# Per-bank broadcasts interleaved inside contractions, a four-deep product ring and reworked waits

A Trainium2 kernel in raw Bass, reviewed for correctness before it was run.

## The reference

~~~python
import numpy as np
import jax
import jax.numpy as jnp
def _softmax(x, axis=-1):
    return jax.nn.softmax(x, axis=axis)
def _gelu(x):
    return jax.nn.gelu(x, approximate=True)
def _silu(x):
    return jax.nn.silu(x)
def _sigmoid(x):
    return jax.nn.sigmoid(x)
def _layernorm(x, axis=-1, eps=1e-05):
    m = jnp.mean(x, axis=axis, keepdims=True)
    v = jnp.var(x, axis=axis, keepdims=True)
    return (x - m) / jnp.sqrt(v + eps)
def _scatter_add(tgt, idx, src, axis=0):
    return tgt.at[idx].add(src)
def _segment_sum(src, seg, n):
    return jax.ops.segment_sum(src, seg, n)
kernel_name = 'mk_rec_standalone_d1_rec_r8_418a83'
def setup_inputs(seed: int=0):
    np.random.seed(seed)
    _w = jnp.asarray
    def _rec_inputs():
        import jax
        import jax.numpy as jnp
        _rk = jax.random.key(seed)
        r_x = 8.71811e-05 + 1.00005 * jax.random.normal(jax.random.fold_in(_rk, 1), (2048, 39, 16), jnp.float32)
        return r_x
    r_x = _rec_inputs()
    def _L0_rec_setup():
        import jax, jax.numpy as jnp
        import numpy as np
        B, F, D = (1024, 39, 16)
        HIDDEN = [128, 128, 128]
        def _cin(x, Ws, bs):
            F0 = x.shape[1]
            h = x
            outs = []
            n = len(Ws)
            for i, (W, b) in enumerate(zip(Ws, bs)):
                L = W.shape[-1]
                Fk = h.shape[1]
                Wr = W.reshape(F0, Fk, L)
                z = jnp.einsum('bfd,bgd->bfgd', x, h)
                cur = jax.nn.relu(jnp.einsum('bfgd,fgl->bld', z, Wr) + b[None, :, None])
                if i != n - 1:
                    h = cur[:, :L // 2]
                    direct = cur[:, L // 2:]
                else:
                    direct = cur
                outs.append(direct)
            return jnp.concatenate(outs, axis=1).sum(-1)
        key = jax.random.key(seed)
        ks = jax.random.split(key, 8)
        x = jax.random.normal(ks[0], (B, F, D), dtype=jnp.float32)
        field_nums = [F]
        Ws, bs = ([], [])
        for i, L in enumerate(HIDDEN):
            fan_in = field_nums[0] * field_nums[-1]
            lim = np.sqrt(6.0 / fan_in)
            Ws.append(jax.random.uniform(ks[1 + i], (fan_in, L), jnp.float32, -lim, lim))
            bs.append(jnp.zeros((L,), jnp.float32))
            field_nums.append(L // 2)
        return {'x': x, 'W0': Ws[0], 'W1': Ws[1], 'W2': Ws[2], 'b0': bs[0], 'b1': bs[1], 'b2': bs[2]}
    _L0_rec_all = _L0_rec_setup()
    _L0_rec_in = {k: v for k, v in _L0_rec_all.items() if k in ('W0', 'W1', 'W2', 'b0', 'b1', 'b2')}
    del _L0_rec_all
    return {'r_x': r_x, 'L0_rec_W0': _L0_rec_in['W0'], 'L0_rec_W1': _L0_rec_in['W1'], 'L0_rec_W2': _L0_rec_in['W2'], 'L0_rec_b0': _L0_rec_in['b0'], 'L0_rec_b1': _L0_rec_in['b1'], 'L0_rec_b2': _L0_rec_in['b2']}
def reference(r_x, L0_rec_W0, L0_rec_W1, L0_rec_W2, L0_rec_b0, L0_rec_b1, L0_rec_b2):
    import jax
    import jax.numpy as jnp
    def _L0_rec_ref(x, W0, W1, W2, b0, b1, b2):
        import jax, jax.numpy as jnp
        import numpy as np
        B, F, D = (1024, 39, 16)
        HIDDEN = [128, 128, 128]
        def _cin(x, Ws, bs):
            F0 = x.shape[1]
            h = x
            outs = []
            n = len(Ws)
            for i, (W, b) in enumerate(zip(Ws, bs)):
                L = W.shape[-1]
                Fk = h.shape[1]
                Wr = W.reshape(F0, Fk, L)
                z = jnp.einsum('bfd,bgd->bfgd', x, h)
                cur = jax.nn.relu(jnp.einsum('bfgd,fgl->bld', z, Wr) + b[None, :, None])
                if i != n - 1:
                    h = cur[:, :L // 2]
                    direct = cur[:, L // 2:]
                else:
                    direct = cur
                outs.append(direct)
            return jnp.concatenate(outs, axis=1).sum(-1)
        return _cin(x, [W0, W1, W2], [b0, b1, b2])
    y = _L0_rec_ref(r_x, L0_rec_W0, L0_rec_W1, L0_rec_W2, L0_rec_b0, L0_rec_b1, L0_rec_b2)
    return y
_drawn_inputs = setup_inputs
def setup_inputs(seed=0):
    import zlib
    import numpy as np
    out = dict(_drawn_inputs(seed))
    spreads = {'L0_rec_b0': (0.0, 0.1), 'L0_rec_b1': (0.0, 0.1), 'L0_rec_b2': (0.0, 0.1)}
    factors = {}
    for name, (base, spread) in spreads.items():
        noise = np.random.default_rng([zlib.crc32(name.encode()), seed]).standard_normal(out[name].shape)
        drawn = base * np.exp(spread * noise) if base else spread * noise
        out[name] = jnp.asarray(drawn.astype(out[name].dtype))
    for name, factor in factors.items():
        out[name] = (out[name] * factor).astype(out[name].dtype)
    return out
~~~

## The kernel before

This version passed the check below.

~~~python
import concourse.bass as bass
from concourse import mybir
from contextlib import ExitStack
F = 39
D = 16
B = 2048
L = 128
H = L // 2
NCOL = 512
BB = NCOL // D
NBLK = B // BB
KS = 3
P0 = KS * F
T0 = 7
K0_LAST = (20 - KS * (T0 - 1)) * F
T1 = (F + 1) // 2
XP = 64 + F
G0, G1 = 4, T1 // 2
SLOTS = list(range(2 * G1 + G0))
S_L0, S_L2 = G1, G1 + G0
LAST_SLOTS = [s for s in SLOTS if not S_L0 <= s < S_L2]
FIRST_SLOTS = [s for s in SLOTS if S_L0 <= s < S_L2]
RING = 6
SUB_DVE = [2, 5, 8, 12, 15, 18, 21]
SUB_POOL = [1, 3, 4, 6, 7, 9, 11, 13, 16, 17, 19, 20, 22, 23]
SPLIT = sorted(SUB_DVE + SUB_POOL)
WHOLE = [s for s in SLOTS if s not in SPLIT and not S_L0 <= s < S_L2]
NBC = G0 + G1
BC_AFTER = [4, 5, 6, 7] + [12 + j for j in range(G1)]
SUB_LAG = 2
EVAC_AFTER = [7, 15, 16, 17, 18, 19, 20, 21, 22, 23, 23]
ACT_RELU_L2_AT, ACT_X_AT, ACT_RELU_L1_AT, ACT_RELU_L0_AT = 3, 9, 13, 17
DVE_SUM_L2_AT, DVE_SUM_L1_AT = 6, 18
POOL_X_AT = 11
def executed(slots, c, s):
    first = len([p for p in slots if p in FIRST_SLOTS])
    upto = len([p for p in slots if p <= s])
    if isinstance(c, int) and c == -1:
        return len([p for p in slots if p in FIRST_SLOTS and p <= s])
    skipped = first if isinstance(c, int) and c == NBLK - 1 and s >= S_L2 else 0
    return c * len(slots) + (first + upto - skipped)
def place(s, last):
    return (len(FIRST_SLOTS) + s - (G0 if last and s >= S_L2 else 0)) % RING
def tiles_of(s):
    if s < S_L0:
        return [2 * s, 2 * s + 1]
    if s < S_L2:
        g = s - S_L0
        return [0] if g == 0 else [2 * g - 1, 2 * g]
    return [2 * (s - S_L2), 2 * (s - S_L2) + 1]
def build(nc, x_t, w0a_d, w0b_d, w1_d, w2_d, eye_d, b0_d, b1_d, b2_d, y_d):
    fp32 = mybir.dt.float32
    f32r = mybir.dt.float32r
    ALU = mybir.AluOpType
    ACT = mybir.ActivationFunctionType
    AX = mybir.AxisListType
    with ExitStack() as ctx:
        def sb(name, shape, dt=fp32):
            return ctx.enter_context(nc.sbuf_tensor(name, shape, dt))
        def sem(name):
            return ctx.enter_context(nc.semaphore(name))
        w0_f = sb("w0_f", [P0, T0, L])
        w12_f = sb("w12_f", [128, len(WHOLE), 2, L])
        w_h = [sb("w0_h", [P0, T0, L], f32r), sb("w1_h", [128, T1, L], f32r), sb("w2_h", [128, T1, L], f32r)]
        w_l = [sb("w0_l", [P0, T0, L], f32r), sb("w1_l", [128, T1, L], f32r), sb("w2_l", [128, T1, L], f32r)]
        eye = sb("eye", [XP, 2 * F + 1])
        pick0 = sb("pick0", [XP, T0 + 1, P0], f32r)
        pick1 = sb("pick1", [XP, T1, 128], f32r)
        bias = sb("bias", [128, 3])
        x_in = sb("x_in", [XP, 2, NCOL])
        x_split = sb("x_split", [XP, 2, NCOL], f32r)
        x_rep = sb("x_rep", [P0, NCOL])
        x_bc = sb("x_bc", [128, T1, NCOL])
        stage = x_bc[:, :, :].rearrange("p t n -> p (t n)")
        at0, at1, at2 = (T1 - 12) * NCOL, (T1 - 10) * NCOL, (T1 - 5) * NCOL
        w0_mirror = stage[0:P0, at0:at0 + T0 * L].rearrange("p (t l) -> p t l", l=L)
        w_full = [w0_f[:, :, :],
                  stage[:, at1:at1 + T1 * L].rearrange("p (t l) -> p t l", l=L),
                  stage[:, at2:at2 + T1 * L].rearrange("p (t l) -> p t l", l=L)]
        z = sb("z", [128, RING, 2, NCOL])
        z_h = sb("z_h", [128, RING, 2, NCOL], f32r)
        z_l = sb("z_l", [128, RING, 2, NCOL], f32r)
        direct01 = sb("direct01", [128, 2, NCOL])
        direct2 = sb("direct2", [128, NCOL])
        y_sum = sb("y_sum", [128, 2, 2, BB])
        acc = [ctx.enter_context(nc.psum_tensor(f"acc{i}", [128, NCOL], fp32)) for i in range(2)]
        h = [ctx.enter_context(nc.psum_tensor(f"h{i}", [128, NCOL], fp32)) for i in range(2)]
        bc = ctx.enter_context(nc.psum_tensor("bc", [128, 2, NCOL], fp32))
        z_psum = ctx.enter_context(nc.psum_tensor("z_psum", [128, 2, NCOL], fp32))
        w0_loaded, w1_loaded, w2_loaded = sem("w0_loaded"), sem("w1_loaded"), sem("w2_loaded")
        w12_whole_loaded, eye_loaded, bias_loaded = sem("w12_whole_loaded"), sem("eye_loaded"), sem("bias_loaded")
        x_cleared = sem("x_cleared")
        w0_summed = sem("w0_summed")
        w_high = sem("w_high")
        w_low = sem("w_low")
        picks_made = sem("picks_made")
        x_loaded = [sem("x_loaded_even"), sem("x_loaded_odd")]
        x_high = sem("x_high")
        x_low = sem("x_low")
        spread = sem("spread")
        evacuated = sem("evacuated")
        h_ready = sem("h_ready")
        acc_drained = sem("acc_drained")
        z_made = sem("z_made")
        zh_made = sem("zh_made")
        zl_dve = sem("zl_dve")
        zl_pool = sem("zl_pool")
        contracted = sem("contracted")
        summed = sem("summed")
        y_stored = [sem("y_stored_even"), sem("y_stored_odd")]
        block = ctx.enter_context(nc.Block())
        def z_of(s, last):
            return z_psum[:, :, :] if s in SUB_DVE else z[:, place(s, last), :, :]
        def load_x(eng, b, par, used):
            if used:
                eng.wait_ge(x_low, b - 1)
            src = x_t[:, bass.ds(b * NCOL, NCOL)]
            eng.dma_start(x_in[0:F, par, :], src).then_inc(x_loaded[par], 16)
            eng.dma_start(x_in[64:XP, par, :], src).then_inc(x_loaded[par], 16)
        def store_y(eng, c, par):
            eng.wait_ge(summed, 2 * c + 2)
            dst = y_d[:, :, bass.ds(c * BB, BB)].rearrange("a p b -> p a b")
            eng.dma_start(dst, y_sum[:, par, :, :]).then_inc(y_stored[par], 16)
        @block.sync
        def _(sp):
            sp.dma_start(eye[:, :], eye_d).then_inc(eye_loaded, 16)
            sp.wait_ge(x_cleared, 1)
            load_x(sp, 0, 0, False)
            load_x(sp, 1, 1, False)
            sp.dma_start(w_full[1], w1_d).then_inc(w1_loaded, 16)
            for n, s in enumerate(WHOLE):
                w_d, t = (w1_d if s < S_L0 else w2_d), tiles_of(s)[0]
                sp.dma_start(w12_f[:, n, :, :], w_d[:, t:t + 2, :]).then_inc(w12_whole_loaded, 16)
            sp.dma_start(w_full[2], w2_d).then_inc(w2_loaded, 16)
            def pair(c, last=False):
                for par in range(2):
                    if not last:
                        load_x(sp, c + par + 2, par, True)
                    store_y(sp, c + par, par)
            with sp.Fori(0, NBLK // 2 - 1) as i:
                pair(2 * i)
            pair(NBLK - 2, last=True)
            sp.wait_ge(y_stored[0], 16 * (NBLK // 2))
            sp.wait_ge(y_stored[1], 16 * (NBLK // 2))
        def pe_spread(pe, k, c, par, free):
            if k == 0:
                pe.wait_ge(x_low, c + 2)
            if k == 0 and free == "loop":
                pe.wait_ge(evacuated, (c + 1) * (G1 + 1))
            if k == 1:
                pe.wait_ge(evacuated, (c + 1) * (G1 + 1) + 1)
            if 1 <= k <= G0:
                pe.wait_ge(z_made, executed(SLOTS, c, S_L0 + k - 1))
            if k > G0:
                pe.wait_ge(evacuated, (c + 1) * (G1 + 1) + 1 + k - G0)
            xs = x_split[:, par, :]
            if k == 0:
                for a in range(2):
                    last = nc.tensor.matmul(bc[0:P0, a, :], pick0[:, a, :], xs, start=True, stop=True)
            elif k < G0:
                for a, t in enumerate(tiles_of(S_L0 + k)):
                    last = nc.tensor.matmul(bc[0:P0, a, :], pick0[:, 1 + t, :], xs, start=True, stop=True)
            else:
                for a, t in enumerate(tiles_of(k - G0)):
                    last = nc.tensor.matmul(bc[:, a, :], pick1[:, t, :], xs, start=True, stop=True)
            last.then_inc(spread, 1)
        def pe_contract(pe, c, par, s, last):
            layer = 1 if s < S_L0 else 0 if s < S_L2 else 2
            stage = 3 * c + (1 if layer == 1 else 2 if layer == 0 or last else 3)
            a = acc[(par + (1 if layer == 1 else 0 if layer == 0 or last else 1)) % 2]
            tiles = tiles_of(s)
            n_tiles = T0 if layer == 0 else T1
            if tiles[0] == 0 and not (isinstance(stage, int) and stage < 2):
                pe.wait_ge(acc_drained, stage - 1)
            slot = place(s, last)
            kp = [K0_LAST if layer == 0 and t == T0 - 1 else P0 if layer == 0 else 128 for t in tiles]
            if s not in SPLIT:
                pe.wait_ge(z_made, executed(SLOTS, c, s))
                for j, t in enumerate(tiles):
                    w = w0_f[0:kp[j], t, :] if layer == 0 else w12_f[:, WHOLE.index(s), j, :]
                    m = nc.tensor.matmul(a[:, :], w, z[0:kp[j], slot, j, :],
                                         start=(t == 0), stop=(t == n_tiles - 1))
            else:
                pe.wait_ge(zh_made, executed(SPLIT, c, s))
                for j, t in enumerate(tiles):
                    for w in (w_h, w_l):
                        m = nc.tensor.matmul(a[:, :], w[layer][0:kp[j], t, :], z_h[0:kp[j], slot, j, :],
                                             start=(t == 0 and w is w_h), stop=False)
                if s in SUB_DVE:
                    pe.wait_ge(zl_dve, executed(SUB_DVE, c, s))
                else:
                    pe.wait_ge(zl_pool, executed(SUB_POOL, c, s))
                for j, t in enumerate(tiles):
                    m = nc.tensor.matmul(a[:, :], w_h[layer][0:kp[j], t, :], z_l[0:kp[j], slot, j, :],
                                         start=False, stop=(t == n_tiles - 1))
            m.then_inc(contracted, 1)
        @block.tensor
        def _(pe):
            pe.wait_ge(picks_made, 2)
            for k in range(G0):
                pe_spread(pe, k, -1, 0, "first")
            pe.wait_ge(w_high, 1)
            pe.wait_ge(w_low, 1)
            for s in FIRST_SLOTS:
                pe_contract(pe, -1, 1, s, False)
            pe.wait_ge(picks_made, 3)
            for k in range(G0, NBC):
                pe_spread(pe, k, -1, 0, "first")
            def pair(c, free="loop", last=False):
                for par in range(2):
                    end = last and par == 1
                    for s in (LAST_SLOTS if end else SLOTS):
                        if free == "first" and par == 0 and s == 0:
                            pe.wait_ge(w12_whole_loaded, 16 * len(WHOLE))
                        if free == "first" and par == 0 and s in (0, S_L2):
                            pe.wait_ge(w_high, 2 if s == 0 else 3)
                            pe.wait_ge(w_low, 2 if s == 0 else 3)
                        pe_contract(pe, c + par, par, s, end)
                        for k in range(NBC):
                            if BC_AFTER[k] == s and not end:
                                pe_spread(pe, k, c + par, (par + 1) % 2, "loop")
            pair(0, free="first")
            with pe.Fori(1, NBLK // 2 - 1) as i:
                pair(2 * i)
            pair(NBLK - 2, last=True)
        def act_split_x(act, b, par, used):
            act.wait_ge(x_loaded[par], 32 * ((b - par) // 2 + 1) if isinstance(b, int) else used)
            nc.scalar.activation(x_split[:, par, :], x_in[:, par, :], ACT.Copy).then_inc(x_high, 1)
        def act_evac(act, c, k):
            act.wait_ge(spread, (c + 1) * NBC + k + 1)
            if k == 0:
                nc.scalar.activation(x_rep[:, :], bc[0:P0, 0, :], ACT.Copy).then_inc(evacuated, 1)
            else:
                g = k - G0
                if not (isinstance(c, int) and c == -1):
                    act.wait_ge(z_made, executed(SLOTS, c, S_L2 + g))
                elif g == T1 // 2 - 6:
                    act.wait_ge(w_low, 3)
                nc.scalar.activation(x_bc[:, 2 * g:2 * g + 2, :], bc[:, :, :], ACT.Copy).then_inc(evacuated, 1)
        def act_round(act, c, s, last):
            if s not in SPLIT:
                return
            act.wait_ge(z_made, executed(SLOTS, c, s))
            slot, n = place(s, last), len(tiles_of(s))
            p = P0 if S_L0 <= s < S_L2 else 128
            nc.scalar.activation(z_h[0:p, slot, 0:n, :], z_of(s, last)[0:p, 0:n, :], ACT.Copy).then_inc(zh_made, 1)
        def act_relu(act, c, par, layer, last):
            stage = {1: 1, 0: 2, 2: 2 if last else 3}[layer]
            a = acc[(par + stage) % 2]
            end = {1: S_L0 - 1, 0: S_L2 - 1, 2: SLOTS[-1]}[layer]
            act.wait_ge(contracted, executed(SLOTS, c, end))
            blk = (par + 1) % 2 if layer == 0 else par
            if layer < 2:
                for half in range(2):
                    nc.scalar.activation(h[layer][H * half:H * half + H, :], a[0:H, :], ACT.Relu,
                                         bias=bias[0:H, layer:layer + 1]).then_inc(h_ready, 1)
                dst = direct01[H:L, blk, :] if layer == 0 else direct01[0:H, blk, :]
                b = c + 1 if layer == 0 else c
                if not (isinstance(b, int) and b < 2):
                    act.wait_ge(summed, 2 * b - 3)
                nc.scalar.activation(dst, a[H:L, :], ACT.Relu, bias=bias[H:L, layer:layer + 1]).then_inc(acc_drained, 1)
            else:
                if not (isinstance(c, int) and c == 0):
                    act.wait_ge(summed, 2 * c)
                nc.scalar.activation(direct2[:, :], a[:, :], ACT.Relu, bias=bias[:, 2:3]).then_inc(acc_drained, 1)
        @block.scalar
        def _(act):
            act.dma_start(w0_f[:, :, :], w0a_d).then_inc(w0_loaded, 16)
            act.dma_start(w0_mirror, w0b_d).then_inc(w0_loaded, 16)
            for n, b_d in enumerate((b0_d, b1_d, b2_d)):
                act.dma_start(bias[:, n:n + 1], b_d.rearrange("(p a) -> p a", a=1)).then_inc(bias_loaded, 16)
            act.wait_ge(eye_loaded, 16)
            nc.scalar.activation(pick0[:, 0, :].rearrange("p (k f) -> p k f", f=F),
                                 eye[:, 0:F].unsqueeze(1).to_broadcast([XP, KS, F]), ACT.Copy).then_inc(picks_made, 1)
            nc.scalar.activation(pick0[:, 1:T0 + 1, :].rearrange("p t (k f) -> p (t k) f", f=F),
                                 bass.AP(tensor=eye, offset=0, ap=[[2 * F + 1, XP], [1, T0 * KS], [1, F]]),
                                 ACT.Copy).then_inc(picks_made, 1)
            act_split_x(act, 0, 0, None)
            act.wait_ge(w0_summed, 1)
            nc.scalar.activation(w_h[0][:, :, :], w_full[0], ACT.Copy).then_inc(w_high, 1)
            act_evac(act, -1, 0)
            for s in FIRST_SLOTS:
                act_round(act, -1, s, False)
            act_split_x(act, 1, 1, None)
            act.wait_ge(w1_loaded, 16)
            nc.scalar.activation(w_h[1][:, :, :], w_full[1], ACT.Copy).then_inc(w_high, 1)
            act.wait_ge(w2_loaded, 16)
            nc.scalar.activation(w_h[2][:, :, :], w_full[2], ACT.Copy).then_inc(w_high, 1)
            act.wait_ge(bias_loaded, 48)
            act_relu(act, -1, 1, 0, False)
            for k in range(G0, NBC):
                act_evac(act, -1, k)
            def pair(c, first=False, last=False):
                for par in range(2):
                    end = last and par == 1
                    for s in (LAST_SLOTS if end else SLOTS):
                        act_round(act, c + par, s, end)
                        if s == ACT_RELU_L2_AT and not (first and par == 0):
                            act_relu(act, c + par - 1, (par + 1) % 2, 2, False)
                        if s == ACT_X_AT and not last:
                            act_split_x(act, c + par + 2, par, 16 * c + 64)
                        if s == (S_L0 - 1 if end else ACT_RELU_L1_AT):
                            act_relu(act, c + par, par, 1, end)
                        if s == ACT_RELU_L0_AT and not end:
                            act_relu(act, c + par, par, 0, False)
                        for n in range(G1 + 1):
                            if EVAC_AFTER[n] == s and not end:
                                act_evac(act, c + par, n + G0 - 1 if n else 0)
            pair(0, first=True)
            with act.Fori(1, NBLK // 2 - 1) as i:
                pair(2 * i)
            pair(NBLK - 2, last=True)
            act_relu(act, NBLK - 1, 1, 2, True)
        def dve_product(dve, c, s, last):
            out = z_of(s, last)
            if s in SUB_DVE and not (isinstance(c, int) and executed(SUB_DVE, c, s) == 1):
                dve.wait_ge(zl_dve, executed(SUB_DVE, c, s) - 1)
            count = executed(SLOTS, c, s)
            if not (isinstance(count, int) and count <= RING):
                dve.wait_ge(contracted, count - RING)
            if s < S_L0 or s >= S_L2:
                layer = 1 if s < S_L0 else 2
                t = tiles_of(s)[0]
                if layer == 1:
                    dve.wait_ge(evacuated, (c + 1) * (G1 + 1) + 1 - (G1 + 1) + s + 1)
                if t == 0:
                    dve.wait_ge(h_ready, 4 * c + 2 if layer == 1 else 4 * c + 4)
                nc.vector.tensor_tensor(out, x_bc[:, t:t + 2, :],
                                        h[layer - 1][:, :].unsqueeze(1).to_broadcast([128, 2, NCOL]),
                                        ALU.mult).then_inc(z_made, 1)
            else:
                k = s - S_L0
                dve.wait_ge(spread, (c + 1) * NBC + k + 1)
                if k == 0:
                    dve.wait_ge(evacuated, (c + 1) * (G1 + 1) + 1)
                    nc.vector.tensor_tensor(out[0:P0, 0, :], bc[0:P0, 1, :], x_rep[:, :],
                                            ALU.mult).then_inc(z_made, 1)
                else:
                    nc.vector.tensor_tensor(out[0:P0, :, :], bc[0:P0, :, :],
                                            x_rep[:, :].unsqueeze(1).to_broadcast([P0, 2, NCOL]),
                                            ALU.mult).then_inc(z_made, 1)
        def low_part(eng, engine, done, mine, c, s, last):
            if s not in mine:
                return
            eng.wait_ge(zh_made, executed(SPLIT, c, s))
            slot, n = place(s, last), len(tiles_of(s))
            p = P0 if S_L0 <= s < S_L2 else 128
            engine.tensor_tensor(z_l[0:p, slot, 0:n, :], z_of(s, last)[0:p, 0:n, :], z_h[0:p, slot, 0:n, :],
                                 ALU.subtract).then_inc(done, 1)
        def dve_sum(dve, c, par, which, last):
            if which == 0:
                dve.wait_ge(acc_drained, 3 * c + 2)
                if not (isinstance(c, int) and c < 2):
                    dve.wait_ge(y_stored[par], 8 * c - 8 * par)
                src = direct01[:, par, :]
            else:
                dve.wait_ge(acc_drained, 3 * c + (3 if last else 4))
                src = direct2[:, :]
            nc.vector.tensor_reduce(y_sum[:, par, which, :], src.rearrange("p (b d) -> p b d", d=D),
                                    AX.X, ALU.add).then_inc(summed, 1)
        @block.vector
        def _(dve):
            nc.vector.memset(x_in[:, :, :], 0.0).then_inc(x_cleared, 1)
            dve.wait_ge(eye_loaded, 16)
            dve.wait_ge(picks_made, 2)
            nc.vector.tensor_copy(pick1[:, :, :].rearrange("p t (f g) -> p (t f) g", g=H),
                                  eye[:, F:2 * F + 1].unsqueeze(2).to_broadcast([XP, F + 1, H])).then_inc(picks_made, 1)
            dve.wait_ge(w0_loaded, 32)
            nc.vector.tensor_tensor(w0_f[:, :, :], w0_f[:, :, :], w0_mirror,
                                    ALU.add).then_inc(w0_summed, 1)
            dve.wait_ge(w_high, 1)
            nc.vector.tensor_tensor(w_l[0][:, :, :], w0_f[:, :, :], w_h[0][:, :, :],
                                    ALU.subtract).then_inc(w_low, 1)
            for s in FIRST_SLOTS:
                dve_product(dve, -1, s, False)
            for s in FIRST_SLOTS:
                low_part(dve, nc.vector, zl_dve, SUB_DVE, -1, s, False)
            for layer in (1, 2):
                dve.wait_ge(w_high, layer + 1)
                nc.vector.tensor_tensor(w_l[layer][:, :, :], w_full[layer], w_h[layer][:, :, :],
                                        ALU.subtract).then_inc(w_low, 1)
            def pair(c, first=False, last=False):
                for par in range(2):
                    end = last and par == 1
                    slots = LAST_SLOTS if end else SLOTS
                    for n, s in enumerate(slots):
                        if end and s == S_L2:
                            for before in slots[n - SUB_LAG:n]:
                                low_part(dve, nc.vector, zl_dve, SUB_DVE, c + par, before, end)
                        dve_product(dve, c + par, s, end)
                        if end and G1 <= n < G1 + SUB_LAG:
                            pass
                        elif n >= SUB_LAG:
                            low_part(dve, nc.vector, zl_dve, SUB_DVE, c + par, slots[n - SUB_LAG], end)
                        elif not (first and par == 0):
                            low_part(dve, nc.vector, zl_dve, SUB_DVE, c + par - 1, SLOTS[n - SUB_LAG], False)
                        if s == DVE_SUM_L2_AT and not (first and par == 0):
                            dve_sum(dve, c + par - 1, (par + 1) % 2, 1, False)
                        if s == DVE_SUM_L1_AT:
                            dve_sum(dve, c + par, par, 0, end)
            pair(0, first=True)
            with dve.Fori(1, NBLK // 2 - 1) as i:
                pair(2 * i)
            pair(NBLK - 2, last=True)
            for s in LAST_SLOTS[-SUB_LAG:]:
                low_part(dve, nc.vector, zl_dve, SUB_DVE, NBLK - 1, s, True)
            dve_sum(dve, NBLK - 1, 1, 1, True)
        def pool_split_x(pool, b, par, before):
            if before is not None:
                pool.wait_ge(zl_pool, before)
            pool.wait_ge(x_high, b + 1)
            nc.gpsimd.tensor_tensor(x_split[64:XP, par, :], x_in[64:XP, par, :], x_split[64:XP, par, :],
                                    ALU.subtract).then_inc(x_low, 1)
            pool.wait_ge(x_low, b + 1)
        @block.gpsimd
        def _(pool):
            pool_split_x(pool, 0, 0, None)
            for s in FIRST_SLOTS:
                low_part(pool, nc.gpsimd, zl_pool, SUB_POOL, -1, s, False)
            pool_split_x(pool, 1, 1, executed(SUB_POOL, -1, S_L2 - 1))
            def pair(c, last=False):
                for par in range(2):
                    end = last and par == 1
                    for s in (LAST_SLOTS if end else SLOTS):
                        low_part(pool, nc.gpsimd, zl_pool, SUB_POOL, c + par, s, end)
                        if s == POOL_X_AT and not last:
                            pool_split_x(pool, c + par + 2, par, executed(SUB_POOL, c + par, s))
            with pool.Fori(0, NBLK // 2 - 1) as i:
                pair(2 * i)
            pair(NBLK - 2, last=True)
def kernel(**inputs):
    import numpy as _np
    import concourse.bacc as _bacc
    from concourse import mybir as _mybir
    from concourse.bass_utils import run_bass_kernel_spmd as _run
    x = _np.asarray(inputs["r_x"])
    x_t = _np.ascontiguousarray(x.transpose(1, 0, 2).reshape(F, B * D))
    w0 = _np.asarray(inputs["L0_rec_W0"]).reshape(F, F, L)
    w0a = _np.zeros((P0, T0, L), w0.dtype)
    w0b = _np.zeros((P0, T0, L), w0.dtype)
    f = _np.arange(F)
    for k in range(20):
        g, t, j = (f + k) % F, k // KS, k % KS
        w0a[j * F:(j + 1) * F, t] = w0[f, g]
        if k:
            w0b[j * F:(j + 1) * F, t] = w0[g, f]
    arrays = {"x_t": x_t, "w0a": w0a, "w0b": w0b}
    for name in ("W1", "W2"):
        w = _np.asarray(inputs["L0_rec_" + name])
        padded = _np.zeros((T1 * 128, L), w.dtype)
        padded[:F * H] = w
        arrays[name] = _np.ascontiguousarray(padded.reshape(T1, 128, L).transpose(1, 0, 2))
    eye = _np.zeros((XP, 2 * F + 1), _np.float32)
    for at in (0, 64):
        eye[at + f, f] = 1
        eye[at + f, F + f] = 1
    arrays["eye"] = eye
    for name in ("b0", "b1", "b2"):
        arrays[name] = _np.ascontiguousarray(inputs["L0_rec_" + name])
    nc = _bacc.Bacc("TRN2", target_bir_lowering=False, num_devices=1)
    args = [nc.dram_tensor("in_" + n, a.shape, _mybir.dt.from_np(a.dtype), kind="ExternalInput").ap()
            for n, a in arrays.items()]
    y_d = nc.dram_tensor("out_y", (2, 128, B), _mybir.dt.float32, kind="ExternalOutput").ap()
    build(nc, *args, y_d)
    r = _run(nc, [{"in_" + n: a for n, a in arrays.items()}], core_ids=[0])
    y = r.results[0]["out_y"]
    rows = _np.concatenate([y[0, H:L], y[0, 0:H], y[1]], axis=0)
    return _np.ascontiguousarray(rows.T)
~~~

## The change

The x broadcasts are split from two-bank pairs into single-bank units: one spread matmul and one evacuation per tile. The spreads are threaded between the halves of many of the contractions, and some after a contraction, so the tensor engine can refill one PSUM bank while ScalarE drains the other. The fp32 product ring shrinks from six places to four, because a split product is free again once its low part has been taken. The wait that protects the `z_h` and `z_l` rings moves from the product on VectorE to the rounding on ScalarE.

~~~diff
--- before.py
+++ after.py
@@ -20,16 +20,17 @@
 S_L0, S_L2 = G1, G1 + G0
 LAST_SLOTS = [s for s in SLOTS if not S_L0 <= s < S_L2]
 FIRST_SLOTS = [s for s in SLOTS if S_L0 <= s < S_L2]
 RING = 6
+ZRING = 4
 SUB_DVE = [2, 5, 8, 12, 15, 18, 21]
 SUB_POOL = [1, 3, 4, 6, 7, 9, 11, 13, 16, 17, 19, 20, 22, 23]
 SPLIT = sorted(SUB_DVE + SUB_POOL)
 WHOLE = [s for s in SLOTS if s not in SPLIT and not S_L0 <= s < S_L2]
-NBC = G0 + G1
-BC_AFTER = [4, 5, 6, 7] + [12 + j for j in range(G1)]
+NBC = 1 + T0 + T1
+SPREAD_AFTER = [2, 4, 6, 8, 10, 12, 14, 16] + [24 + j for j in range(T1)]
 SUB_LAG = 2
-EVAC_AFTER = [7, 15, 16, 17, 18, 19, 20, 21, 22, 23, 23]
+EVAC_AFTER = [6, 13, 14, 14, 15, 15, 16, 16, 17, 17, 18, 18, 19, 19, 20, 20, 21, 21, 22, 22, 23]
 ACT_RELU_L2_AT, ACT_X_AT, ACT_RELU_L1_AT, ACT_RELU_L0_AT = 3, 9, 13, 17
 DVE_SUM_L2_AT, DVE_SUM_L1_AT = 6, 18
 POOL_X_AT = 11
 def executed(slots, c, s):
@@ -38,10 +39,20 @@
     if isinstance(c, int) and c == -1:
         return len([p for p in slots if p in FIRST_SLOTS and p <= s])
     skipped = first if isinstance(c, int) and c == NBLK - 1 and s >= S_L2 else 0
     return c * len(slots) + (first + upto - skipped)
-def place(s, last):
-    return (len(FIRST_SLOTS) + s - (G0 if last and s >= S_L2 else 0)) % RING
+def place(s, last, ring=RING):
+    return (len(FIRST_SLOTS) + s - (G0 if last and s >= S_L2 else 0)) % ring
+def earlier(c, s, n, last):
+    if isinstance(c, int) and c == -1:
+        return (c, s - n) if s - n >= S_L0 else None
+    order = LAST_SLOTS if last else SLOTS
+    at = order.index(s) - n
+    if at >= 0:
+        return c, order[at]
+    if isinstance(c, int) and c == 0:
+        return (-1, FIRST_SLOTS[at]) if -at <= len(FIRST_SLOTS) else None
+    return c - 1, SLOTS[at]
 def tiles_of(s):
     if s < S_L0:
         return [2 * s, 2 * s + 1]
     if s < S_L2:
@@ -76,9 +87,9 @@
         w0_mirror = stage[0:P0, at0:at0 + T0 * L].rearrange("p (t l) -> p t l", l=L)
         w_full = [w0_f[:, :, :],
                   stage[:, at1:at1 + T1 * L].rearrange("p (t l) -> p t l", l=L),
                   stage[:, at2:at2 + T1 * L].rearrange("p (t l) -> p t l", l=L)]
-        z = sb("z", [128, RING, 2, NCOL])
+        z = sb("z", [128, ZRING, 2, NCOL])
         z_h = sb("z_h", [128, RING, 2, NCOL], f32r)
         z_l = sb("z_l", [128, RING, 2, NCOL], f32r)
         direct01 = sb("direct01", [128, 2, NCOL])
         direct2 = sb("direct2", [128, NCOL])
@@ -109,9 +120,9 @@
         summed = sem("summed")
         y_stored = [sem("y_stored_even"), sem("y_stored_odd")]
         block = ctx.enter_context(nc.Block())
         def z_of(s, last):
-            return z_psum[:, :, :] if s in SUB_DVE else z[:, place(s, last), :, :]
+            return z_psum[:, :, :] if s in SUB_DVE else z[:, place(s, last, ZRING), :, :]
         def load_x(eng, b, par, used):
             if used:
                 eng.wait_ge(x_low, b - 1)
             src = x_t[:, bass.ds(b * NCOL, NCOL)]
@@ -141,31 +152,29 @@
                 pair(2 * i)
             pair(NBLK - 2, last=True)
             sp.wait_ge(y_stored[0], 16 * (NBLK // 2))
             sp.wait_ge(y_stored[1], 16 * (NBLK // 2))
-        def pe_spread(pe, k, c, par, free):
-            if k == 0:
+        def pe_spread(pe, u, c, par):
+            first = isinstance(c, int) and c == -1
+            evacs = 1 + T1
+            if u == 0:
                 pe.wait_ge(x_low, c + 2)
-            if k == 0 and free == "loop":
-                pe.wait_ge(evacuated, (c + 1) * (G1 + 1))
-            if k == 1:
-                pe.wait_ge(evacuated, (c + 1) * (G1 + 1) + 1)
-            if 1 <= k <= G0:
-                pe.wait_ge(z_made, executed(SLOTS, c, S_L0 + k - 1))
-            if k > G0:
-                pe.wait_ge(evacuated, (c + 1) * (G1 + 1) + 1 + k - G0)
+            if u < 2:
+                if not first:
+                    pe.wait_ge(evacuated, (c + 1) * evacs - 1 + u)
+            elif u == 2:
+                pe.wait_ge(evacuated, (c + 1) * evacs + 1)
+            elif u <= T0 + 2:
+                pe.wait_ge(z_made, executed(SLOTS, c, S_L0 + u // 2 - 1))
+            else:
+                pe.wait_ge(evacuated, (c + 1) * evacs + u - T0 - 1)
             xs = x_split[:, par, :]
-            if k == 0:
-                for a in range(2):
-                    last = nc.tensor.matmul(bc[0:P0, a, :], pick0[:, a, :], xs, start=True, stop=True)
-            elif k < G0:
-                for a, t in enumerate(tiles_of(S_L0 + k)):
-                    last = nc.tensor.matmul(bc[0:P0, a, :], pick0[:, 1 + t, :], xs, start=True, stop=True)
-            else:
-                for a, t in enumerate(tiles_of(k - G0)):
-                    last = nc.tensor.matmul(bc[:, a, :], pick1[:, t, :], xs, start=True, stop=True)
-            last.then_inc(spread, 1)
-        def pe_contract(pe, c, par, s, last):
+            if u <= T0:
+                m = nc.tensor.matmul(bc[0:P0, u % 2, :], pick0[:, u, :], xs, start=True, stop=True)
+            else:
+                m = nc.tensor.matmul(bc[:, u % 2, :], pick1[:, u - T0 - 1, :], xs, start=True, stop=True)
+            m.then_inc(spread, 1)
+        def pe_contract(pe, c, par, s, last, between):
             layer = 1 if s < S_L0 else 0 if s < S_L2 else 2
             stage = 3 * c + (1 if layer == 1 else 2 if layer == 0 or last else 3)
             a = acc[(par + (1 if layer == 1 else 0 if layer == 0 or last else 1)) % 2]
             tiles = tiles_of(s)
@@ -177,71 +186,82 @@
             if s not in SPLIT:
                 pe.wait_ge(z_made, executed(SLOTS, c, s))
                 for j, t in enumerate(tiles):
                     w = w0_f[0:kp[j], t, :] if layer == 0 else w12_f[:, WHOLE.index(s), j, :]
-                    m = nc.tensor.matmul(a[:, :], w, z[0:kp[j], slot, j, :],
+                    if j == 1:
+                        between(2 * s)
+                    m = nc.tensor.matmul(a[:, :], w, z_of(s, last)[0:kp[j], j, :],
                                          start=(t == 0), stop=(t == n_tiles - 1))
+                if len(tiles) == 1:
+                    between(2 * s)
             else:
                 pe.wait_ge(zh_made, executed(SPLIT, c, s))
                 for j, t in enumerate(tiles):
                     for w in (w_h, w_l):
                         m = nc.tensor.matmul(a[:, :], w[layer][0:kp[j], t, :], z_h[0:kp[j], slot, j, :],
                                              start=(t == 0 and w is w_h), stop=False)
+                between(2 * s)
                 if s in SUB_DVE:
                     pe.wait_ge(zl_dve, executed(SUB_DVE, c, s))
                 else:
                     pe.wait_ge(zl_pool, executed(SUB_POOL, c, s))
                 for j, t in enumerate(tiles):
                     m = nc.tensor.matmul(a[:, :], w_h[layer][0:kp[j], t, :], z_l[0:kp[j], slot, j, :],
                                          start=False, stop=(t == n_tiles - 1))
             m.then_inc(contracted, 1)
+            between(2 * s + 1)
         @block.tensor
         def _(pe):
             pe.wait_ge(picks_made, 2)
-            for k in range(G0):
-                pe_spread(pe, k, -1, 0, "first")
+            for u in range(T0 + 1):
+                pe_spread(pe, u, -1, 0)
             pe.wait_ge(w_high, 1)
             pe.wait_ge(w_low, 1)
             for s in FIRST_SLOTS:
-                pe_contract(pe, -1, 1, s, False)
+                pe_contract(pe, -1, 1, s, False, lambda half: None)
             pe.wait_ge(picks_made, 3)
-            for k in range(G0, NBC):
-                pe_spread(pe, k, -1, 0, "first")
-            def pair(c, free="loop", last=False):
+            for u in range(T0 + 1, NBC):
+                pe_spread(pe, u, -1, 0)
+            def pair(c, first=False, last=False):
                 for par in range(2):
                     end = last and par == 1
                     for s in (LAST_SLOTS if end else SLOTS):
-                        if free == "first" and par == 0 and s == 0:
+                        if first and par == 0 and s == 0:
                             pe.wait_ge(w12_whole_loaded, 16 * len(WHOLE))
-                        if free == "first" and par == 0 and s in (0, S_L2):
+                        if first and par == 0 and s in (0, S_L2):
                             pe.wait_ge(w_high, 2 if s == 0 else 3)
                             pe.wait_ge(w_low, 2 if s == 0 else 3)
-                        pe_contract(pe, c + par, par, s, end)
-                        for k in range(NBC):
-                            if BC_AFTER[k] == s and not end:
-                                pe_spread(pe, k, c + par, (par + 1) % 2, "loop")
-            pair(0, free="first")
+                        def spreads(half):
+                            for u in range(NBC):
+                                if SPREAD_AFTER[u] == half and not end:
+                                    pe_spread(pe, u, c + par, (par + 1) % 2)
+                        pe_contract(pe, c + par, par, s, end, spreads)
+            pair(0, first=True)
             with pe.Fori(1, NBLK // 2 - 1) as i:
                 pair(2 * i)
             pair(NBLK - 2, last=True)
         def act_split_x(act, b, par, used):
             act.wait_ge(x_loaded[par], 32 * ((b - par) // 2 + 1) if isinstance(b, int) else used)
             nc.scalar.activation(x_split[:, par, :], x_in[:, par, :], ACT.Copy).then_inc(x_high, 1)
-        def act_evac(act, c, k):
-            act.wait_ge(spread, (c + 1) * NBC + k + 1)
-            if k == 0:
+        def act_evac(act, c, n):
+            if n == 0:
+                act.wait_ge(spread, (c + 1) * NBC + 1)
                 nc.scalar.activation(x_rep[:, :], bc[0:P0, 0, :], ACT.Copy).then_inc(evacuated, 1)
-            else:
-                g = k - G0
-                if not (isinstance(c, int) and c == -1):
-                    act.wait_ge(z_made, executed(SLOTS, c, S_L2 + g))
-                elif g == T1 // 2 - 6:
-                    act.wait_ge(w_low, 3)
-                nc.scalar.activation(x_bc[:, 2 * g:2 * g + 2, :], bc[:, :, :], ACT.Copy).then_inc(evacuated, 1)
+                return
+            t = n - 1
+            act.wait_ge(spread, (c + 1) * NBC + T0 + 2 + t)
+            if not (isinstance(c, int) and c == -1):
+                act.wait_ge(z_made, executed(SLOTS, c, S_L2 + t // 2))
+            elif t == T1 - 12:
+                act.wait_ge(w_low, 3)
+            nc.scalar.activation(x_bc[:, t, :], bc[:, t % 2, :], ACT.Copy).then_inc(evacuated, 1)
         def act_round(act, c, s, last):
             if s not in SPLIT:
                 return
-            act.wait_ge(z_made, executed(SLOTS, c, s))
+            count = executed(SLOTS, c, s)
+            act.wait_ge(z_made, count)
+            if not (isinstance(count, int) and count <= RING):
+                act.wait_ge(contracted, count - RING)
             slot, n = place(s, last), len(tiles_of(s))
             p = P0 if S_L0 <= s < S_L2 else 128
             nc.scalar.activation(z_h[0:p, slot, 0:n, :], z_of(s, last)[0:p, 0:n, :], ACT.Copy).then_inc(zh_made, 1)
         def act_relu(act, c, par, layer, last):
@@ -287,10 +307,10 @@
             act.wait_ge(w2_loaded, 16)
             nc.scalar.activation(w_h[2][:, :, :], w_full[2], ACT.Copy).then_inc(w_high, 1)
             act.wait_ge(bias_loaded, 48)
             act_relu(act, -1, 1, 0, False)
-            for k in range(G0, NBC):
-                act_evac(act, -1, k)
+            for n in range(1, T1 + 1):
+                act_evac(act, -1, n)
             def pair(c, first=False, last=False):
                 for par in range(2):
                     end = last and par == 1
                     for s in (LAST_SLOTS if end else SLOTS):
@@ -302,11 +322,11 @@
                         if s == (S_L0 - 1 if end else ACT_RELU_L1_AT):
                             act_relu(act, c + par, par, 1, end)
                         if s == ACT_RELU_L0_AT and not end:
                             act_relu(act, c + par, par, 0, False)
-                        for n in range(G1 + 1):
+                        for n in range(T1 + 1):
                             if EVAC_AFTER[n] == s and not end:
-                                act_evac(act, c + par, n + G0 - 1 if n else 0)
+                                act_evac(act, c + par, n)
             pair(0, first=True)
             with act.Fori(1, NBLK // 2 - 1) as i:
                 pair(2 * i)
             pair(NBLK - 2, last=True)
@@ -314,26 +334,29 @@
         def dve_product(dve, c, s, last):
             out = z_of(s, last)
             if s in SUB_DVE and not (isinstance(c, int) and executed(SUB_DVE, c, s) == 1):
                 dve.wait_ge(zl_dve, executed(SUB_DVE, c, s) - 1)
-            count = executed(SLOTS, c, s)
-            if not (isinstance(count, int) and count <= RING):
-                dve.wait_ge(contracted, count - RING)
+            before = earlier(c, s, ZRING, last)
+            if s not in SUB_DVE and before:
+                if before[1] in SUB_POOL:
+                    dve.wait_ge(zl_pool, executed(SUB_POOL, *before))
+                elif before[1] not in SPLIT:
+                    dve.wait_ge(contracted, executed(SLOTS, *before))
             if s < S_L0 or s >= S_L2:
                 layer = 1 if s < S_L0 else 2
                 t = tiles_of(s)[0]
                 if layer == 1:
-                    dve.wait_ge(evacuated, (c + 1) * (G1 + 1) + 1 - (G1 + 1) + s + 1)
+                    dve.wait_ge(evacuated, c * (T1 + 1) + 1 + 2 * (s + 1))
                 if t == 0:
                     dve.wait_ge(h_ready, 4 * c + 2 if layer == 1 else 4 * c + 4)
                 nc.vector.tensor_tensor(out, x_bc[:, t:t + 2, :],
                                         h[layer - 1][:, :].unsqueeze(1).to_broadcast([128, 2, NCOL]),
                                         ALU.mult).then_inc(z_made, 1)
             else:
                 k = s - S_L0
-                dve.wait_ge(spread, (c + 1) * NBC + k + 1)
+                dve.wait_ge(spread, (c + 1) * NBC + 2 * k + 2)
                 if k == 0:
-                    dve.wait_ge(evacuated, (c + 1) * (G1 + 1) + 1)
+                    dve.wait_ge(evacuated, (c + 1) * (T1 + 1) + 1)
                     nc.vector.tensor_tensor(out[0:P0, 0, :], bc[0:P0, 1, :], x_rep[:, :],
                                             ALU.mult).then_inc(z_made, 1)
                 else:
                     nc.vector.tensor_tensor(out[0:P0, :, :], bc[0:P0, :, :],
~~~

## The check

The check is the build for the chip, then a run in the instruction-level simulator with its race detector on. The run must end, and the outputs must be finite and agree with the reference within bounds. The ways it can end:

A. it passes
B. a data race: two accesses to the same memory (SBUF, PSUM or DRAM) that nothing orders, a PSUM bank conflict among them
C. a semaphore race: a wait that different increments can meet, or an increment or clear that is not ordered with a wait and can change what the wait sees
D. deadlock or hang: instructions wait on each other for ever, whether the build finds the cycle, the simulator stops, or the run times out
E. NaN or inf turns up in an output or on the way
F. wrong values: finite, but they differ from the reference by more than the check allows
G. a read of memory that was never written or still holds another tile's data, or an access out of bounds
H. the build refuses the kernel: no space, an operand or instruction that the hardware rules do not allow, or a check of the builder such as low-precision accumulation
I. the chip stops the program with an error

## The review, before the run

**`bc` banks (two, refilled by `u % 2`).** With `NBC = 28` spreads and 21 evacuations per round:
- u=0 waits for (c+1)*21-1, which is evacuation n=19 of the round before (tile 18, bank 0). u=1 waits for n=20 (bank 1).
- u=2 waits for the `x_rep` copy. u=3..9 wait for the layer-0 product that read the bank (`S_L0 + u // 2 - 1`).
- u≥10 waits for evacuation n=u-9, which is tile u-10, the previous user of that bank.
- Readers match: product k needs `2 * k + 2` spreads, and evacuation of tile t needs `T0 + 2 + t`. PE, ACT and DVE never share a bank unordered.

**`x_bc`, `x_rep`, `x_split`.** Layer 1 waits for `c * (T1 + 1) + 1 + 2 * (s + 1)`, which is exact. The overwrite waits for `S_L2 + t // 2`. The staged weights from tile 8 up are guarded by `w_low` 3. ACT rewrites `x_split` only after all spreads of the previous round. Safe.

**Deadlock.** The tight places are these:
- PE in the middle of slot 3 needs ACT past slot 6, which needs contracted slot 0.
- PE in the middle of slot 4 needs product 10, which needs `zl_pool` of slot 6, again contracted slot 0.
- PE in the middle of slot 5 needs product 11, which needs ACT rounds 7 and 8, so contracted slots 1 and 2.
- From slot 13 on, PE in the middle of slot s needs ACT's evacuation after slot s. That needs product s+1 and hence `zl_pool` of s-3 at most, or contracted slot 10 for product 14.

All are reachable.

**`z_h`, `z_l` (ring of 6).** `act_round` waits `contracted, count - RING` before writing, and `low_part` follows through `zh_made`. The places stay consecutive into the last block. The irregular start (first-slot places 2..5, then 4) is covered because slot 0 of block 0 waits for `h_ready` 2, behind contracted 4.

**`z` (ring of 4).** The new guard looks exactly four slots back:
- pool predecessor: wait `zl_pool`
- unsplit predecessor: wait `contracted`
- DVE predecessor: no wait, since that product lives in `z_psum`

In the last case the real previous occupant is eight or more slots back, so something else must order it:
- Slots 6, 9, 16, 19 and 1 are covered by neighbouring waits (contracted 0, `zl_pool` 3, contracted 10 or `zl_pool` 6, `zl_pool` 13 or 9, and `zl_pool` 20).
- Slot 22 is different. Its predecessor 18 is in `SUB_DVE`. Place 2 was last filled by slot 14, which is in `WHOLE`, so PE itself reads that z.

In an ordinary round, slot 22 is saved by accident. Spread u=13 follows slot 14 on PE, and ACT waits for it in evacuation n=6 after slot 16. `zh_made` of slot 18 comes later, and DVE waits for that in `low_part(18)` before product 22.

Block 63 has no spreads and no evacuations (`not end`). Counts relative to 63*24 are slot 9 = 14, slot 14 = 15, slot 18 = 19. Before product 22, DVE knows only the following:
- `zl_pool` of slot 16, whose ACT round waited for contracted 11
- `zh_made` of slot 18, whose ACT round waited for contracted 13
- `h_ready` and `acc_drained` from the layer-1 relu, which waited for contracted 14

Slot 14 is contracted 15. The first ACT round that waits for it is slot 20. DVE takes no wait that depends on that round before it writes place 2 for slot 22.

So the write to `z[:, 2]` by product 22 and PE's read of it in slot 14 are unordered in the last block. The old `dve.wait_ge(contracted, count - RING)` on every product ordered them. In time they are several slots apart, so values would probably be right, but a happens-before detector reports the pair.

**Other checks.** Each semaphore in the changed paths is raised by one engine in order. PSUM is exactly eight banks and SBUF use shrinks. Shapes, `pick0[:, u]` indexing and numerics are unchanged.

Least trusted: the unguarded `SUB_DVE` predecessor case in `dve_product`, at slot 22 of the final block.

A 21%, B 69%, C 2%, D 4%, E 0.5%, F 1%, G 0.5%, H 2%, I 0%.
Forecast: B.

## The result

The version failed with a data race.

~~~text
RaceCondition: Single-core race (core 0)
WRITE(z) without proper synchronization with prior op READ(z) which is PE instruction #10121, but this WRITE is only synchronized with PE instructions through #10120.
Prior Instruction I-1751 :  PE Matmult wait:S[z_made]>=1527 out=[dt.float32@acc1_set:[[512, 128], [1, 512]]] in=[dt.float32@z_set+2048:[[4096, 128], [1, 512]], dt.float32@w12_f_set+256:[[512, 128], [1, 128]]] start_tensor_calc=True stop_tensor_calc=False tile_size=(128, 128) tile_position=(0, 0) 
Current Instruction I-3584 : DVE TensorTensor out=[dt.float32@z_set+2048:[[4096, 128], [1, 1024]]] in=[dt.float32@x_bc_set+8192:[[10240, 128], [1, 1024]], dt.float32@h1_set:[[512, 128], [0, 2], [1, 512]]] op=AluOpType.mult  update:S[z_made]++1
~~~

## Why

The fault is in the new guard for the fp32 product ring in `dve_product`:

`before = earlier(c, s, ZRING, last)`
`if s not in SUB_DVE and before:`

The branches below it handle two kinds of slot four back. A `SUB_POOL` slot gets a `zl_pool` wait, and an unsplit slot gets a `contracted` wait. A `SUB_DVE` slot gets no wait, because `z_of` puts its product in `z_psum`. That slot never touched the place in `z`. The place still belongs to an earlier slot, and nothing here looks for it.

The printed operands identify the pair.

- **The read.** It waits for `z_made` 1527. In block 63, `executed(SLOTS, 63, 14)` is 63*24 + 4 + 15 - 4 = 1527, so this is slot 14. `w12_f_set+256` agrees: `WHOLE` is [0, 14], and entry 1 starts at 2*128 = 256. `z_set+2048` is place 2, since `place(14, True, 4)` is 14 % 4 and each place holds 1024 elements. Slot 14 is unsplit, so PE reads `z` directly.
- **The write.** It reads `x_bc_set+8192`, which is tile 16, together with `h1`. Layer 2 starts at tile 2*(s - 14), so s = 22. `place(22, True, 4)` is also 2.

Slot 18 lies between them at place 2, but it is in `SUB_DVE`. Product 22 finds 18 as its predecessor and issues no wait.

The waits DVE has already made do not reach slot 14's matmuls. In counts above 1512:

- `zl_pool` of slot 16 follows an ACT round that waited for `contracted` 11.
- `zh_made` of slot 18 follows one that waited for 13.
- The layer-1 relu, which ACT runs after round 9, waited for 14, which is slot 9.
- Slot 14 is 15, and the first ACT round that waits for 15 is slot 20. DVE takes nothing from that round before product 22.

PE goes straight from slot 9 to slot 14 in the last block. The report that DVE is ordered only through #10120, one before the read, fits this.

Ordinary blocks are covered indirectly. Spread u=13 follows slot 14 on PE. ACT waits for it in evacuation n=6, before round 18, and DVE waits for round 18 in `low_part`. The last block has neither spreads nor evacuations (`not end`). The detector's first report falls in block 63, which agrees.

The old `dve.wait_ge(contracted, count - RING)` gave product 22 a bound of 23 - 6 = 17, past 15. The change removed it from DVE and put it in `act_round`. There it protects `z_h` and `z_l`, but not this DVE write.

No repair is shown. The smallest one the evidence supports, not run, keeps stepping back past `SUB_DVE` slots (the irregular start of block 0 still rests on `h_ready`):

~~~python
back = ZRING
before = earlier(c, s, back, last)
while before and before[1] in SUB_DVE:
    back += ZRING
    before = earlier(c, s, back, last)
~~~

For slot 22 in block 63 this lands on slot 14 and waits for `contracted` 1527. By reading, that orders this pair, because DVE then waits for the last matmul that reads the place. Each added wait looks back at least eight slots, while no spread on PE waits more than six products ahead, so by reading it adds no cycle.

The single-bank spreads, the `bc` waits and the evacuation schedule do not cause the fault; in ordinary blocks one spread and its evacuation happen to order the pair. The evidence does not settle whether a later race or wrong value follows, since the run stopped at this report.

## On a chip

A chip could be harmed: product 22 would overwrite operands that slot 14's matmuls have yet to read, giving wrong sums without an error, because the overview page of the Trainium skill says engines run in parallel and are ordered only by semaphores. By the code, the window opens only if PE falls several slots behind DVE in the last block. The report lists the read as the prior operation, so nothing shown demonstrates an actual corruption.

## The review in hindsight

The review was right, down to the block, the slot pair, the place and the missing count. The deciding step was to distrust the silent branch of the guard: "In the last case the real previous occupant is eight or more slots back, so something else must order it". It then listed each slot with a `SUB_DVE` predecessor and named a covering wait for each except slot 22.

The second step that mattered was asking what supplied the order for slot 22 in an ordinary block. The answer was a spread and an evacuation, and both are switched off by `not end`. Recounting block 63 gave 14 as the most DVE could know and 15 as what it needed. The tool's 1527 is that 15 above 1512.

No real flaw shows in the steps that decided it. Its remark that values would probably be right stays open, because the run ended at the race.

## What to carry to other kernels

When a ring guard looks back a fixed number of entries and some entries do not use the ring, find the last entry that used the same place and check that its last reader is waited for. When a blanket wait is replaced by waits per case, list every case that now gets none and name the line that orders it. Recount the shortened last trip separately, because order borrowed from unrelated work, such as the spreads and evacuations here, disappears when that trip drops the work.
